# A change to a kernel

A Trainium2 kernel in Tile. Each change is traced through the code before it is run; then its result is given, and at the end why.

## The inputs

From the reference program:

~~~python
kernel_name = 'mk_cond_resid_d2_seqx_r2_6e4bb0'
_drawn_inputs = setup_inputs
def setup_inputs(seed: int=0):
    np.random.seed(seed)
    _w = jnp.asarray
    def _rec_inputs():
        import jax
        import jax.numpy as jnp
        _rk = jax.random.key(seed)
        x = -1.528e-05 + 0.9999 * jax.random.normal(jax.random.fold_in(_rk, 1), (128, 128, 512), jnp.float32)
        _lenS = 128 - jax.random.randint(jax.random.fold_in(_rk, 7), (128,), 0, max(1, 128 // 4) + 1, jnp.int32)
        _lenS2 = 128 - jax.random.randint(jax.random.fold_in(_rk, 8), (128,), 0, max(1, 128 // 4) + 1, jnp.int32)
        cond_1024 = -0.00608245 + 1.00131 * jax.random.normal(jax.random.fold_in(_rk, 11), (128, 512), jnp.float32)
        return (x, cond_1024)
    x, cond_1024 = _rec_inputs()
    def _L0_cond_setup():
        import jax, jax.numpy as jnp
        import numpy as np
        LATENT = 512
        key = jax.random.key(seed)
        k1, k2, k3, k4 = jax.random.split(key, 4)
        B, T, D = (64, 256, LATENT)
        h_t = jax.random.normal(k1, (B, D), dtype=jnp.float32)
        z = jax.random.normal(k2, (B, T, D), dtype=jnp.float32)
        bound = 1.0 / np.sqrt(2 * D)
        W = jax.random.uniform(k3, (D, 2 * D), minval=-bound, maxval=bound, dtype=jnp.float32)
        b = jax.random.uniform(k4, (D,), minval=-bound, maxval=bound, dtype=jnp.float32)
        alpha = jnp.full((D,), 0.1, dtype=jnp.float32)
        return {'h_t': h_t, 'z': z, 'W': W, 'b': b, 'alpha': alpha}
    _L0_cond_all = _L0_cond_setup()
    _L0_cond_in = {k: v for k, v in _L0_cond_all.items() if k in ('W', 'b', 'alpha')}
    del _L0_cond_all
    def _L1_cond_setup():
        import jax, jax.numpy as jnp
        import numpy as np
        N, T, D, H = (64, 256, 512, 512)
        key = jax.random.key(seed)
        k1, k2, k3, k4 = jax.random.split(key, 4)
        x = jax.random.normal(k1, (N, T, D), dtype=jnp.float32)
        h0 = jax.random.normal(k2, (N, H), dtype=jnp.float32)
        Wx = jax.random.normal(k3, (D, H), dtype=jnp.float32) / jnp.sqrt(jnp.float32(D))
        Wh = jax.random.normal(k4, (H, H), dtype=jnp.float32) / jnp.sqrt(jnp.float32(H))
        b = jnp.zeros((H,), dtype=jnp.float32)
        return {'x': x, 'h0': h0, 'Wx': Wx, 'Wh': Wh, 'b': b}
    _L1_cond_all = _L1_cond_setup()
    _L1_cond_in = {k: v for k, v in _L1_cond_all.items() if k in ('Wx', 'Wh', 'b')}
    del _L1_cond_all
    return {'x': x, 'cond_1024': cond_1024, 'L0_cond_W': _L0_cond_in['W'], 'L0_cond_b': _L0_cond_in['b'], 'L0_cond_alpha': _L0_cond_in['alpha'], 'L1_cond_Wx': _L1_cond_in['Wx'], 'L1_cond_Wh': _L1_cond_in['Wh'], 'L1_cond_b': _L1_cond_in['b']}
def setup_inputs(seed=0):
    import zlib
    import numpy as np
    out = dict(_drawn_inputs(seed))
    spreads = {'L0_cond_alpha': (0.10000000149011612, 0.6), 'L1_cond_b': (0.0, 0.1)}
    factors = {'L0_cond_b': 26.719}
    for name, (base, spread) in spreads.items():
        noise = np.random.default_rng([zlib.crc32(name.encode()), seed]).standard_normal(out[name].shape)
        drawn = base * np.exp(spread * noise) if base else spread * noise
        out[name] = jnp.asarray(drawn.astype(out[name].dtype))
    for name, factor in factors.items():
        out[name] = (out[name] * factor).astype(out[name].dtype)
    return out
~~~

## The kernel

This version passes the check below.

~~~python
from contextlib import ExitStack
import concourse.bass as bass
import concourse.tile as tile
from concourse import mybir
from concourse._compat import with_exitstack
F32 = mybir.dt.float32
AF = mybir.ActivationFunctionType
ALU = mybir.AluOpType
@with_exitstack
def kernel_body(
    ctx: ExitStack,
    tc: tile.TileContext,
    x: bass.AP,
    cond: bass.AP,
    w0: bass.AP,
    b0: bass.AP,
    alpha: bass.AP,
    wx1: bass.AP,
    wh1: bass.AP,
    b1: bass.AP,
    out: bass.AP,
):
    nc = tc.nc
    N, T, D = x.shape
    P = 128
    C = D // P
    Q = 4
    S = 32
    G = 4
    H = G // 2
    NG = T // G
    LAG = 2 * G
    assert N == P and D == Q * C * S and T % G == 0
    const = ctx.enter_context(tc.tile_pool(name="const", bufs=1))
    xpool = ctx.enter_context(tc.tile_pool(name="xpool", bufs=6))
    opool = ctx.enter_context(tc.tile_pool(name="opool", bufs=3))
    tpool = ctx.enter_context(tc.tile_pool(name="tpool", bufs=5))
    spool = ctx.enter_context(tc.tile_pool(name="spool", bufs=1))
    cpool = ctx.enter_context(tc.tile_pool(name="cpool", bufs=2))
    hpool = ctx.enter_context(tc.tile_pool(name="hpool", bufs=2))
    work = ctx.enter_context(tc.tile_pool(name="work", bufs=2))
    psum = ctx.enter_context(tc.tile_pool(name="psum", bufs=1, space=bass.MemoryType.PSUM))
    plan = []
    def at(time, fn, *args):
        plan.append((time, len(plan), fn, args))
    STATE, PRODUCT = 3.57, 1.73
    start, clock = [], 17.0
    for t in range(T + LAG + 4):
        start.append(clock)
        g, k = divmod(t, G)
        of_step = 1 if k == G - 1 else 2
        layers = (t < T) + (t >= LAG)
        groups = (g + 1 < NG) + (1 <= g <= NG)
        busy = STATE * layers + PRODUCT * of_step * groups + (STATE if t < G - 1 else 0.0)
        clock += max(busy, STATE + (3.0 if t < T else 0.7))
    x_in = {}
    x_view = x.rearrange("(a i) t (q r) -> t q i a r", i=S, q=Q)
    o_view = out.rearrange("(a i) t (q r) -> t q i a r", i=S, q=Q)
    both = (nc.sync, nc.scalar)
    def load_x(t, engine=nc.sync):
        x_in[t] = xpool.tile([P, C, P], F32, tag="x", name=f"x_{t}")
        for q in range(Q):
            engine.dma_start(out=x_in[t][q * S : (q + 1) * S], in_=x_view[t, q])
    def store(t, o):
        for q in range(Q):
            engine = both[q % 2] if t == T - 1 else nc.sync
            engine.dma_start(out=o_view[t, q], in_=o[q * S : (q + 1) * S])
    w_in = {}
    def load_w0(h, name):
        view = w0.rearrange("(a i) (h q r) -> h q i a r", i=S, h=2, q=Q)[h]
        tile_ = tpool.tile([P, C, G, P], F32, tag="T", name=f"{name}_in")
        w_in[name] = tile_.rearrange("p a m r -> p (a m) r")
        for q in range(Q):
            both[q % 2].dma_start(out=w_in[name][q * S : (q + 1) * S], in_=view[q])
    def load_w1(w, name):
        view = w.rearrange("(q c j) n -> q j c n", q=Q, c=C)
        tile_ = tpool.tile([P, C, G, P], F32, tag="T", name=f"{name}_in")
        w_in[name] = tile_.rearrange("p c m r -> p c (m r)")
        for q in range(Q):
            nc.sync.dma_start(out=w_in[name][q * S : (q + 1) * S], in_=view[q])
    rows = const.tile([P, S], F32, tag="rows", name="rows")
    per_feature = const.tile([P, S], F32, tag="per_feature", name="per_feature")
    leak = const.tile([P, C], F32, tag="leak", name="leak")
    cond_in = work.tile([P, C, P], F32, tag="s", name="cond_in")
    condT = const.tile([P, C, P], F32, tag="condT", name="condT")
    def load_small():
        nc.gpsimd.memset(rows, 0.0)
        cond_view = cond.rearrange("(a i) (q r) -> q i a r", i=S, q=Q)
        for q in range(Q):
            nc.gpsimd.dma_start(out=cond_in[q * S : (q + 1) * S], in_=cond_view[q])
        for i, v in enumerate((b0, alpha, b1)):
            view = v.rearrange("(q c j) -> q c j", q=Q, c=C)
            for q in range(Q):
                nc.gpsimd.dma_start(
                    out=rows[q * S + i * C : q * S + i * C + C], in_=view[q]
                )
    def small_vectors():
        nc.vector.transpose(per_feature, rows)
        nc.vector.tensor_scalar(leak, per_feature[:, C : 2 * C], -1.0, 1.0, ALU.mult, ALU.add)
    def from_natural(dst, src):
        nc.vector.transpose(
            dst.rearrange("p c (a i) -> p c a i", i=S), src.rearrange("p a (c j) -> p c a j", j=S)
        )
    def to_natural(dst, src):
        nc.vector.transpose(
            dst.rearrange("p a (c j) -> p c a j", j=S), src.rearrange("p c (a i) -> p c a i", i=S)
        )
    def transpose_w0(w_T, name, kc):
        nc.vector.transpose(
            w_T[:, kc].rearrange("p m (q i) -> p m q i", i=S),
            w_in[name].rearrange("p (q m) (c j) -> p c m q j", q=Q, j=S)[:, kc],
        )
    def permute_w1(w_P, name, kc):
        nc.scalar.copy(
            w_P[:, kc].rearrange("p m (q j) -> p m q j", q=Q),
            w_in[name][:, kc].rearrange("p (q m j) -> p m q j", q=Q, m=C),
        )
    class Layer:
        def __init__(self, name, bias):
            self.name, self.bias = name, bias
            self.sums, self.kept, self.bank, self.pre, self.state = {}, {}, {}, {}, {}
            self.w = const.tile([P, C, C, P], F32, tag=f"w{name}", name=f"w{name}")
            self.wh = const.tile([P, C, C, P], F32, tag=f"wh{name}", name=f"wh{name}")
            self.right = {1: self.block(0, 0), 2: self.block(1, 0), 3: self.block(1, 1)}
            for i in (4, 5, 6, 7):
                self.right[i] = const.tile([P, 2, 2, P], F32, tag=f"w{name}{i}", name=f"w{name}{i}")
        def block(self, k, n):
            return self.w[:, 2 * k : 2 * k + 2, 2 * n : 2 * n + 2, :]
        def combine_weights(self, i, eng):
            r, b = self.right, self.block
            one, two = {
                5: (b(0, 1), b(0, 0)), 6: (b(1, 1), r[5]), 7: (b(1, 1), b(0, 1)), 4: (b(1, 0), r[6])
            }[i]
            eng.tensor_tensor(r[i], one, two, ALU.subtract)
        def act(self, g, i, k):
            return ring[g][:, 2 * k : 2 * k + 2, H * i : H * i + H, :]
        def add_up(self, g, i):
            n, a, s = self.name, lambda i, k: self.act(g, i, k), self.sums
            s[g, i] = spool.tile([P, 2, H, P], F32, tag=f"s{n}_{i}", name=f"s{n}_{g}_{i}")
            if i == 1:
                nc.gpsimd.tensor_tensor(s[g, i], a(1, 0), a(1, 1), ALU.add)
            else:
                one, two = {
                    2: (s[g, 1], a(0, 0)), 3: (a(0, 0), a(1, 0)), 4: (a(0, 1), s.get((g, 2)))
                }[i]
                nc.gpsimd.tensor_tensor(s[g, i], one, two, ALU.subtract)
        def left(self, g, i):
            if i in (1, 2, 4):
                return self.act(g, *{1: (0, 0), 2: (0, 1), 4: (1, 1)}[i])
            return self.sums[g, {5: 1, 6: 2, 7: 3, 3: 4}[i]]
        def multiply(self, g, i, tag, first):
            if first:
                self.bank[tag] = psum.tile(
                    [P, 2, H * P], F32, tag=f"ps{tag}{self.name}", name=f"ps{tag}{self.name}_{g}_{i}"
                )
            ps, a, w = self.bank[tag], self.left(g, i), self.right[i]
            for m in range(2):
                for c in range(2):
                    nc.tensor.matmul(
                        ps[:, m], w[:, c, m, :], a[:, c],
                        start=first and m == 0 and c == 0, stop=c == 1, skip_group_check=True,
                    )
        def evacuate(self, dst, tag, half):
            for m in range(2):
                f = 2 * half + m
                nc.scalar.activation(
                    dst[:, m].rearrange("p h b -> p (h b)"), self.bank[tag][:, m], AF.Identity,
                    bias=self.bias[:, f : f + 1],
                )
        def keep(self, g, i, tag, half):
            s = spool.tile([P, 2, H, P], F32, tag=f"k{self.name}_{i}", name=f"k{self.name}_{g}_{i}")
            self.evacuate(s, tag, half)
            self.kept[i] = s
        def result(self, g, i, half):
            self.pre[g, i, half] = cpool.tile(
                [P, 2, H, P], F32, tag=f"c{self.name}_{i}{half}", name=f"c{self.name}_{g}_{i}{half}",
                bufs=1 + i,
            )
            return self.pre[g, i, half]
        def add(self, g, i, half, tag, kept):
            flat = lambda s: s.rearrange("p m h b -> p m (h b)")
            nc.vector.tensor_tensor(
                flat(self.result(g, i, half)), self.bank[tag], flat(self.kept[kept]), ALU.add
            )
        def last(self, g):
            self.evacuate(self.result(g, 1, 0), "x", 0)
        def products(self, g, k, time):
            if not 0 <= g < NG:
                return time
            for i, tag, first, fn, args in (
                ((1, "x", True, self.keep, (g, "p1", "x", 0)),
                 (5, "v", True, self.keep, (g, "p5", "v", 1))),
                ((6, "x", False, self.keep, (g, "u2", "x", 1)),
                 (3, "v", False, self.add, (g, 0, 1, "v", "u2"))),
                ((7, "x", False, self.add, (g, 1, 1, "x", "p5")),
                 (2, "v", True, self.add, (g, 0, 0, "v", "p1"))),
                ((4, "x", False, self.last, (g,)),),
            )[k]:
                at(time, self.multiply, g, i, tag, first)
                time += PRODUCT
                at(time + 0.05, fn, *args)
            return time
        def from_inputs(self, t, half):
            g, k = divmod(t, G)
            return self.pre[g, k // H, half][:, :, k % H]
        def state_bank(self, t, half):
            self.state[t, half] = psum.tile(
                [P, 2, P], F32, tag=f"ps{half}{self.name}", name=f"ps{half}{self.name}_{t}"
            )
            return self.state[t, half]
        def seed(self, t, half):
            nc.scalar.copy(self.state_bank(t, half), self.from_inputs(t, half))
        def state_product(self, t, half, h):
            alone = (t, half) not in self.state
            ps = self.state_bank(t, half) if alone else self.state[t, half]
            for m in range(2):
                for c in range(C):
                    nc.tensor.matmul(
                        ps[:, m], self.wh[:, c, 2 * half + m, :], h[t - 1][:, c],
                        start=alone and m == 0 and c == 0, stop=c == C - 1, skip_group_check=True,
                    )
        def input_product(self, t):
            g, k = divmod(t, G)
            ps = [self.state_bank(t, half) for half in range(2)]
            for c in range(C):
                for m in range(C):
                    nc.tensor.matmul(
                        ps[m // 2][:, m % 2], self.w[:, c, m, :], ring[g][:, c, k],
                        start=c == 0 and m % 2 == 0, stop=False, skip_group_check=True,
                    )
    L0, L1 = Layer("a", per_feature[:, 0:C]), Layer("b", per_feature[:, 2 * C : 3 * C])
    ring = {}
    h0, h1, s0 = {-1: condT}, {-1: condT}, {}
    two = (slice(0, 2), slice(2, 4))
    def prepare_x(t):
        g, k = divmod(t, G)
        if k == 0:
            ring[g] = tpool.tile([P, C, G, P], F32, tag="T", name=f"T_{g}")
        from_natural(ring[g][:, :, k, :], x_in.pop(t))
    def at_of(t):
        g, k = divmod(t, G)
        return ring[g][:, :, k]
    def gate0(t, i):
        if i == 0:
            s0[t] = work.tile([P, C, P], F32, tag="s", name=f"s_{t}")
            h0[t] = hpool.tile([P, C, P], F32, tag="h0", name=f"h0_{t}")
        ps = L0.state.pop((t, i))
        if t < G:
            for m in range(2):
                f = 2 * i + m
                nc.scalar.activation(s0[t][:, f], ps[:, m], AF.Sigmoid, bias=L0.bias[:, f : f + 1])
        else:
            nc.scalar.activation(s0[t][:, two[i]], ps, AF.Sigmoid)
    def mix0(t, i):
        s = s0[t]
        nc.vector.tensor_tensor(s[:, two[i]], s[:, two[i]], at_of(t)[:, two[i]], ALU.mult)
        for m in (2 * i, 2 * i + 1):
            nc.vector.scalar_tensor_tensor(
                s[:, m], h0[t - 1][:, m], leak[:, m : m + 1], s[:, m], ALU.mult, ALU.add
            )
    def tanh0(t, i):
        nc.scalar.activation(h0[t][:, two[i]], s0[t][:, two[i]], AF.Tanh)
    def residual(t, i, h):
        r = at_of(t)[:, two[i]]
        nc.gpsimd.tensor_tensor(r, r, h[t][:, two[i]], ALU.add)
    def tanh1(t, i):
        if i == 0:
            h1[t] = hpool.tile([P, C, P], F32, tag="h1", name=f"h1_{t}")
        ps = L1.state.pop((t, i))
        if t == 0:
            first = work.tile([P, 2, P], F32, tag="first", name=f"first_{i}")
            nc.vector.tensor_tensor(first, ps, L1.from_inputs(t, i), ALU.add)
            ps = first
        nc.scalar.activation(h1[t][:, two[i]], ps, AF.Tanh)
    def finish(t):
        o = opool.tile([P, C, P], F32, tag="o", name=f"o_{t}")
        to_natural(o, at_of(t))
        store(t, o)
    at(0.0, load_small)
    at(0.1, load_x, 0)
    at(0.2, load_w0, 1, "wz")
    at(0.3, load_w0, 0, "wh0")
    at(0.4, load_x, 1, nc.scalar)
    for n, t in enumerate((4, 5, 6, 7)):
        at(0.5 + 0.01 * n, load_x, t)
    at(8.0, prepare_x, 0)
    at(8.01, load_x, 2)
    at(8.02, load_w1, wx1, "wx")
    at(8.03, load_w1, wh1, "wh1")
    for kc in range(C):
        at(8.5 + 0.7 * kc, transpose_w0, L0.w, "wz", kc)
    at(11.5, L0.input_product, 0)
    at(13.0, from_natural, condT, cond_in)
    at(13.1, small_vectors)
    for kc in range(C):
        at(13.5 + 0.7 * kc, transpose_w0, L0.wh, "wh0", kc)
    at(17.0, prepare_x, 1)
    at(17.01, load_x, 3)
    for n, t in enumerate((4, 5)):
        at(17.1 + 0.7 * n, prepare_x, t)
    for n, i in enumerate((5, 7, 6, 4)):
        at(start[0] + (5.0, 9.0, 9.7, 10.4)[n], L0.combine_weights, i, nc.vector)
    for n, t in enumerate((6, 7)):
        at(start[0] + 6.5 + 0.7 * n, prepare_x, t)
    for n, i in enumerate((1, 2, 4, 3)):
        at(start[0] + 8.0 + 1.3 * n, L0.add_up, 1, i)
    at(start[1] + 1.0, prepare_x, 2)
    at(start[2] + 1.0, prepare_x, 3)
    for kc in range(C):
        at(start[2] + 6.0 + 1.5 * kc, permute_w1, L1.w, "wx", kc)
        at(start[5] + 5.0 + 1.5 * kc, permute_w1, L1.wh, "wh1", kc)
    for n, i in enumerate((5, 6, 7, 4)):
        at(start[3] + 3.0 + 1.3 * n, L1.combine_weights, i, nc.gpsimd)
    for t in range(T + LAG):
        g, k = divmod(t, G)
        now = start[t]
        if t + 3 * G < T + G and t + 2 * G < T:
            at(now + 0.01, load_x, t + 2 * G)
        if t < T:
            for i in range(2):
                end = now + STATE * (1 + i) / 2
                at(now + STATE * i / 2, L0.state_product, t, i, h0)
                at(end + 0.05, gate0, t, i)
                at(end + 0.5, mix0, t, i)
                at(end + 1.75, tanh0, t, i)
                if t + 1 >= G and t + 1 < T:
                    at(end + 2.2, L0.seed, t + 1, i)
                at(end + 2.3, residual, t, i, h0)
            now += STATE
        if t < G - 1:
            at(now + 0.6, L0.input_product, t + 1)
            now += STATE
        u = t - LAG
        if u >= 0:
            for i in range(2):
                end = now + STATE * (1 + i) / 2
                at(now + STATE * i / 2, L1.state_product, u, i, h1)
                at(end + 0.05, tanh1, u, i)
                if u + 1 < T:
                    at(end + 0.5, L1.seed, u + 1, i)
                at(end + 0.6, residual, u, i, h1)
            at(end + 1.4, finish, u)
            now += STATE
        now = L0.products(g + 1, k, now)
        now = L1.products(g - 1, k, now)
        if t + LAG < T:
            at(0.45 * start[t] + 0.55 * start[t + 1], prepare_x, t + LAG)
        if k == G - 1:
            a, b, c = start[t + 1], start[t + 2], start[t + 3]
            for i, due0, due1 in (
                (1, a - 0.25 * (a - start[t]), max(a - 0.12 * (a - start[t]), start[t] + STATE + 2.4)),
                (2, a + 0.07 * (b - a), a + 0.2 * (b - a)),
                (4, a + 0.55 * (b - a), a + 0.65 * (b - a)),
                (3, b + 0.45 * (c - b), b + 0.55 * (c - b)),
            ):
                if g + 2 < NG:
                    at(due0, L0.add_up, g + 2, i)
                if g < NG:
                    at(due1, L1.add_up, g, i)
    with tc.manual_schedule():
        for _, _, fn, args in sorted(plan, key=lambda p: p[:2]):
            fn(*args)
_INS = [
    "x", "cond_1024", "L0_cond_W", "L0_cond_b", "L0_cond_alpha",
    "L1_cond_Wx", "L1_cond_Wh", "L1_cond_b",
]
_OUTS = [((128, 128, 512), "float32")]
def kernel(**inputs):
    import numpy as _np
    import concourse.bacc as _bacc
    import concourse.tile as _tile
    from concourse import mybir as _mybir
    from concourse.bass_utils import run_bass_kernel_spmd as _run
    nc = _bacc.Bacc("TRN2", target_bir_lowering=False, num_devices=1)
    arrays, args = {}, []
    for name in _INS:
        a = _np.ascontiguousarray(inputs[name])
        arrays[f"in_{name}_dram"] = a
        args.append(nc.dram_tensor(f"in_{name}_dram", a.shape, _mybir.dt.from_np(a.dtype), kind="ExternalInput").ap())
    for i, (shape, dtype) in enumerate(_OUTS):
        dt = _mybir.dt.from_np(_np.dtype(dtype))
        args.append(nc.dram_tensor(f"out_{i}_dram", shape, dt, kind="ExternalOutput").ap())
    with _tile.TileContext(nc) as tc:
        kernel_body(tc, *args)
    r = _run(nc, [arrays], core_ids=[0])
    got = tuple(r.results[0][f"out_{i}_dram"] for i in range(len(_OUTS)))
    return got[0]
~~~

## The check

Each version is built for the chip and then run in the instruction-level simulator with its race detector on. The run must end, and the outputs must be finite and agree with the reference within bounds. A version can fail by a data race, a semaphore race, a deadlock, NaN or inf, wrong values, a read of memory that it has not written, or a refusal by the build. The simulator fills memory that was never written with NaN and refuses most reads of bytes that still belong to an earlier tile. Tile gives a tile its slot at its first write; tiles of one tag take their slots in the order in which the code first writes them, while other ready work may be reordered; a deadlock over slots is found when the kernel is built.

## Change 1, to the kernel above

~~~diff
--- before.py
+++ after.py
@@ -44,14 +44,16 @@
     def at(time, fn, *args):
         plan.append((time, len(plan), fn, args))
     STATE, PRODUCT = 3.57, 1.73
-    start, clock = [], 17.0
+    def share(t):
+        g, k = divmod(t, G)
+        return (((), (0, 1), (2, 3), (4, 5, 6)) if g == 0 else ((0, 1), (2, 3), (4, 5), (6,)))[k]
+    start, clock = [], 15.0
     for t in range(T + LAG + 4):
         start.append(clock)
-        g, k = divmod(t, G)
-        of_step = 1 if k == G - 1 else 2
+        g = t // G
         layers = (t < T) + (t >= LAG)
         groups = (g + 1 < NG) + (1 <= g <= NG)
-        busy = STATE * layers + PRODUCT * of_step * groups + (STATE if t < G - 1 else 0.0)
+        busy = STATE * layers + PRODUCT * len(share(t)) * groups + (STATE if t < G - 1 else 0.0)
         clock += max(busy, STATE + (3.0 if t < T else 0.7))
     x_in = {}
     x_view = x.rearrange("(a i) t (q r) -> t q i a r", i=S, q=Q)
@@ -184,18 +186,20 @@
             )
         def last(self, g):
             self.evacuate(self.result(g, 1, 0), "x", 0)
-        def products(self, g, k, time):
+        def products(self, g, places, time):
             if not 0 <= g < NG:
                 return time
-            for i, tag, first, fn, args in (
-                ((1, "x", True, self.keep, (g, "p1", "x", 0)),
-                 (5, "v", True, self.keep, (g, "p5", "v", 1))),
-                ((6, "x", False, self.keep, (g, "u2", "x", 1)),
-                 (3, "v", False, self.add, (g, 0, 1, "v", "u2"))),
-                ((7, "x", False, self.add, (g, 1, 1, "x", "p5")),
-                 (2, "v", True, self.add, (g, 0, 0, "v", "p1"))),
-                ((4, "x", False, self.last, (g,)),),
-            )[k]:
+            order = (
+                (1, "x", True, self.keep, (g, "p1", "x", 0)),
+                (5, "v", True, self.keep, (g, "p5", "v", 1)),
+                (6, "x", False, self.keep, (g, "u2", "x", 1)),
+                (3, "v", False, self.add, (g, 0, 1, "v", "u2")),
+                (7, "x", False, self.add, (g, 1, 1, "x", "p5")),
+                (2, "v", True, self.add, (g, 0, 0, "v", "p1")),
+                (4, "x", False, self.last, (g,)),
+            )
+            for place in places:
+                i, tag, first, fn, args = order[place]
                 at(time, self.multiply, g, i, tag, first)
                 time += PRODUCT
                 at(time + 0.05, fn, *args)
@@ -277,35 +281,35 @@
         to_natural(o, at_of(t))
         store(t, o)
     at(0.0, load_small)
-    at(0.1, load_x, 0)
-    at(0.2, load_w0, 1, "wz")
+    at(0.1, load_w0, 1, "wz")
+    at(0.2, load_x, 0)
     at(0.3, load_w0, 0, "wh0")
     at(0.4, load_x, 1, nc.scalar)
     for n, t in enumerate((4, 5, 6, 7)):
         at(0.5 + 0.01 * n, load_x, t)
-    at(8.0, prepare_x, 0)
-    at(8.01, load_x, 2)
-    at(8.02, load_w1, wx1, "wx")
-    at(8.03, load_w1, wh1, "wh1")
+    at(7.0, prepare_x, 0)
+    at(7.01, load_x, 2)
     for kc in range(C):
-        at(8.5 + 0.7 * kc, transpose_w0, L0.w, "wz", kc)
-    at(11.5, L0.input_product, 0)
-    at(13.0, from_natural, condT, cond_in)
-    at(13.1, small_vectors)
+        at(7.5 + 0.7 * kc, transpose_w0, L0.w, "wz", kc)
+    at(10.0, L0.input_product, 0)
+    at(10.1, from_natural, condT, cond_in)
     for kc in range(C):
-        at(13.5 + 0.7 * kc, transpose_w0, L0.wh, "wh0", kc)
-    at(17.0, prepare_x, 1)
-    at(17.01, load_x, 3)
+        at(10.5 + 0.7 * kc, transpose_w0, L0.wh, "wh0", kc)
+    at(14.0, small_vectors)
+    at(14.1, prepare_x, 1)
+    at(14.11, load_x, 3)
+    at(14.12, load_w1, wx1, "wx")
+    at(14.13, load_w1, wh1, "wh1")
     for n, t in enumerate((4, 5)):
-        at(17.1 + 0.7 * n, prepare_x, t)
-    for n, i in enumerate((5, 7, 6, 4)):
-        at(start[0] + (5.0, 9.0, 9.7, 10.4)[n], L0.combine_weights, i, nc.vector)
+        at(14.2 + 0.1 * n, prepare_x, t)
     for n, t in enumerate((6, 7)):
-        at(start[0] + 6.5 + 0.7 * n, prepare_x, t)
+        at(start[0] + 6.0 + 0.1 * n, prepare_x, t)
+    for n, i in enumerate((5, 6, 4, 7)):
+        at(start[0] + 6.5 + 0.1 * n, L0.combine_weights, i, nc.vector)
     for n, i in enumerate((1, 2, 4, 3)):
-        at(start[0] + 8.0 + 1.3 * n, L0.add_up, 1, i)
-    at(start[1] + 1.0, prepare_x, 2)
-    at(start[2] + 1.0, prepare_x, 3)
+        at(start[0] + 6.7 + 0.1 * n, L0.add_up, 1, i)
+    at(start[0] + 7.0, prepare_x, 2)
+    at(start[1] + 7.0, prepare_x, 3)
     for kc in range(C):
         at(start[2] + 6.0 + 1.5 * kc, permute_w1, L1.w, "wx", kc)
         at(start[5] + 5.0 + 1.5 * kc, permute_w1, L1.wh, "wh1", kc)
@@ -324,7 +328,8 @@
                 at(end + 0.5, mix0, t, i)
                 at(end + 1.75, tanh0, t, i)
                 if t + 1 >= G and t + 1 < T:
-                    at(end + 2.2, L0.seed, t + 1, i)
+                    due = start[G] - 1.5 + 0.4 * i if t == G - 1 else end + 2.2
+                    at(due, L0.seed, t + 1, i)
                 at(end + 2.3, residual, t, i, h0)
             now += STATE
         if t < G - 1:
@@ -341,9 +346,11 @@
                 at(end + 0.6, residual, u, i, h1)
             at(end + 1.4, finish, u)
             now += STATE
-        now = L0.products(g + 1, k, now)
-        now = L1.products(g - 1, k, now)
-        if t + LAG < T:
+        now = L0.products(g + 1, share(t), now)
+        now = L1.products(g - 1, share(t), now)
+        if t < G:
+            at(start[t + 1] + 7.5, prepare_x, t + LAG)
+        elif t + LAG < T:
             at(0.45 * start[t] + 0.55 * start[t + 1], prepare_x, t + LAG)
         if k == G - 1:
             a, b, c = start[t + 1], start[t + 2], start[t + 3]
~~~

### Trace

**Step 1. The diff in order.**
- Timing: `share(t)` is new, the clock starts at 15.0 instead of 17.0, and `busy` uses `len(share(t))`. Every `start[t]` moves, and with it the order of `plan`.
- `products` takes a tuple of places into `order`. It touches PSUM tags `psx*`, `psv*`, the kept tiles and the `c*` tags.
- The opening is reordered: tags `x` and `T`, `condT`, `per_feature`, `right[4..7]` and the `sa_*` sums of group 1.
- `seed(4, i)` is issued at `start[G] - 1.5 + 0.4 * i`; it writes banks `ps0a` and `ps1a`.
- The calls become `products(g ± 1, share(t), now)`, and `prepare_x(t + LAG)` for t < 4 moves to `start[t + 1] + 7.5`. This concerns x tiles 8 to 11 and `ring[2]`.

**Step 2. The clock.** For t=0, `share` is empty: 3.57 + 3.57 = 7.14, so start[1] = 22.14. For t=1 and t=2 there are two products: 3.57 + 3.46 + 3.57 = 10.60, so start[2] = 32.74 and start[3] = 43.34. For t=3 there are three products and no input product: 3.57 + 5.19 = 8.76, so start[4] = 52.10. For t=4, groups = 2: 3.57 + 6.92 = 10.49, so start[5] = 62.59 and start[6] = 73.08. The floor 3.57 + 3.0 never binds here. The functions run in the order of `sorted(plan, key=lambda p: p[:2])`, so these numbers decide which access is written first.

**Step 3. `products` and `share`.** Are all seven places issued once per group, in order? For group 0 steps the tuples are (), 0–1, 2–3, 4–6; later 0–1, 2–3, 4–5, 6. Both cover 0..6. In the pass over group 1 of L0: product 1 at 29.28, 5 at 31.01, 6 at 39.88, 3 at 41.61, 7 at 46.91, 2 at 48.64, 4 at 50.37. Product 4 accumulates into bank x after `add` of product 7 at 48.69. Product 2 opens a new `psva` tile after the `add` at 43.39 that reads the old one. In the steady state g ≥ 1 gives the same two, two, two, one as before. `L1.products(-1, …)` returns at `if not 0 <= g < NG`. The order holds.

**Step 4. Weights and sums of group 1.** `combine_weights` now runs 5, 6, 4, 7 from 21.5. `6` needs `r[5]` and `4` needs `r[6]`, both written just before; `7` needs only blocks of `w`. Sums of group 1 start at 21.7 and read t=6, 7, prepared at 21.0 and 21.1. `add_up(1, 4)` at 21.9 follows `add_up(1, 2)` at 21.8. All are vector or GpSimd operations on SBUF, legal operands.

**Step 5. Opening and slots.** First writes of tag `T` with 5 slots: wz, wh0, T_0 (7.0), wx and wh1 (14.1), then T_1 at 14.2. T_1 needs a released slot; wz is last read at 9.6. T_2 is first written by `prepare_x(8)` at 22.14 + 7.5 = 29.64, when wh0 has been read for the last time at 12.6. Tag `x` has six slots: 0, 1, 4, 5, 6, 7, then 2 after `prepare_x(0)` and 3 after `prepare_x(1)`. x_8 at 15.01 has the slot of x_4 or x_5, read at 14.2 and 14.3. No load waits for a release written later.

`input_product(0)` at 10.0 follows the last weight transpose at 9.6. Products for t=1, 2, 3 at 19.17, 26.31, 36.91 follow `prepare_x` at 14.1, 22.0, 29.14. `small_vectors` at 14.0 precedes the first gate at 16.84.

**Step 6. The seed of step 4.** Is `pre[1,0,0]` there? `add(1,0,0,…)` is at 50.42, and `seed(4,0)` is at 50.60. Half 1 was added at 43.39. The banks `ps0a` and `ps1a` had all 256 columns written by matmuls for t=3. The Trainium skill's PSUM page states that scalar-engine writes leave the written-bits alone and that a matmul without the first flag adds where the bit is set; so the state product adds onto the seed. This closes on the 0.18 margin between 50.42 and 50.60.

**Step 7. Moved `prepare_x` against its readers.** The new line is `at(start[t + 1] + 7.5, prepare_x, t + LAG)`. It gives:
- t=0: x_8 at 29.64
- t=1: x_9 at 40.24
- t=2: x_10 at 43.34 + 7.5 = 50.84
- t=3: x_11 at 52.10 + 7.5 = 59.60

All the loads are earlier (x_11 at 43.35), so `x_in.pop` finds its tile. Who reads `ring[2]` first? At t=3, `k == G - 1` and g=0, so the unchanged block issues `at(due0, L0.add_up, g + 2, i)` for group 2. For i=1, due0 = a − 0.25·(a − start[3]) = 52.10 − 2.19 = 49.91.

**Step 8. What that call reads.** `add_up(2, 1)` executes `nc.gpsimd.tensor_tensor(s[g, i], a(1, 0), a(1, 1), ALU.add)`. `act(g, 1, k)` is `ring[g][:, 2k:2k+2, 2:4, :]`, since H = 2. The time places 2 and 3 of `ring[2]` are t = 10 and 11. They are written at 50.84 and 59.60, both after 49.91. So the read is written before both writes.

Could another line fill those places? Only `prepare_x` writes `ring[g]` apart from `residual`, which for t=10 comes much later. The tile T_2 exists (first write at 29.64), so there is no KeyError. Its places 0 and 1 are written, but places 2 and 3 are not, and the slot was used before by an input weight tile.

**Step 9. Could the ordering machinery rescue it?** Dependencies follow the order of the code, so the later `prepare_x` only becomes a write after that read. In the version before, x_11 was prepared at 0.55 of step 3 and the sum was due at 0.75 of it, so the order held there. Here the sum is ahead of x_10 by 0.93 and of x_11 by 9.69. `add_up(2, 2)` at 52.83 inherits the fault; `add_up(2, 4)` at 57.87 inherits it through `s[2, 2]`. For T_3 the `elif` keeps the old formula; x_12 comes at 57.87, ahead of x_11, harmless since the tiles differ. For t=7, x_15 at 0.55 of the step precedes the sum at 0.75, so only group 2 is hit.

**Step 10. Forecast.** Everything else examined closes. The one fault is certain on every schedule: the sum of group 2 reads half of T_2 before anything writes it there. Those bytes still carry the previous tile of that slot, and the simulator should refuse the read before any wrong value reaches the output. Wrong values would be the second choice if the read were let through; no cycle over slots is seen that would stop the build first.

Verdict before the run: it reads memory that it has not written, or goes out of bounds (chance of passing: 3 in 100).

### Result

The version read memory that it had not written, or went out of bounds.

~~~text
RuntimeError: Attempt to read data for sbuf tensor T_2_344 (id: 47) accessed memory that's potentially conflicting with
  - wh0_in_128 (line 73, id: 25)
~~~

## Trying a fix

Steps 7 and 8 found it: T_2_344 (id: 47) is ring[2], and wh0_in_128 (line 73, id: 25) is its slot's former tile, still present in time places 2 and 3. Preparing x_10 and x_11 must precede 49.91; only places 0 and 1 can wait.

~~~diff
--- before.py
+++ after.py
@@ -349,5 +349,5 @@
         now = L0.products(g + 1, share(t), now)
         now = L1.products(g - 1, share(t), now)
-        if t < G:
+        if t < H:
             at(start[t + 1] + 7.5, prepare_x, t + LAG)
         elif t + LAG < T:
~~~

With H = 2, x_8 and x_9 stay at 29.64 and 40.24, while x_10 moves to 38.57 and x_11 to 48.16. All four precede the sum at 49.91, and their loads come earlier, the last at 43.35. No tile or slot is added, and T_2 keeps its first write. The remaining risk is a later fault hidden by this one, such as the 0.18 margin of the seed of step 4; that margin holds on paper. Chance of passing: 91 in 100.

The patched version passed the check.

The run confirms that with x_10 and x_11 written before the first sum of group 2 the whole version passes; the patched version was not run on a chip. The patch cures the fault. It gives up the later placement for t = 2 and 3, which return to the earlier formula, and keeps it for t = 0 and 1. The moved seed and the reordered opening were run only together with the rest. The code shows no other place to mend.

## Why change 1 failed

Dependencies follow the order in which the code writes the accesses, so a read written before its producer waits for nothing from it. That order comes from the sorted plan; the refusal of stale bytes is the check's rule. Before the change, t = 10 and 11 were both prepared at 0.55 of their steps, ahead of the sum at 0.75 of step 3. A chip (not run) would be harmed too: by the code, the sum would take leftover weights into group 2's products.

The trace in hindsight. Steps 7 and 8 decided it, with the slot found in step 5. The patched version, which moves only t = 10 and t = 11, passed the check, so the 0.18 margin of step 6 and the reordered opening of steps 4 and 5 hold in the simulator. Step 9's later sums, `add_up(2, 2)` and `add_up(2, 4)`, inherit the same fault; the patch covers them. No second fault showed.

To carry over. When a hand-timed plan moves the writes of a tile filled in parts, compute the new time of each part and compare it with every read of that part, including reads in unchanged lines that are timed from other step starts.
